# A change to a kernel

A Trainium2 kernel in raw Bass. Each change is traced through the code before it is run; then its result is given, and at the end why.

## The inputs

From the reference program:

~~~python
kernel_name = 'mk_audio_tower_d2_tok_aud1d256_r4_503f62'
~~~

The reference program's inputs, by name, type and shape:

~~~text
x: float32 [64, 8192]
L0_tok_w1: float32 [16, 2, 3]
L0_tok_b1: float32 [16]
L0_tok_g1: float32 [16]
L0_tok_be1: float32 [16]
L0_tok_m1: float32 [16]
L0_tok_v1: float32 [16]
L0_tok_w2: float32 [64, 16, 3]
L0_tok_b2: float32 [64]
L0_tok_g2: float32 [64]
L0_tok_be2: float32 [64]
L0_tok_m2: float32 [64]
L0_tok_v2: float32 [64]
L0_tok_wq: float32 [8, 64]
L0_tok_bq: float32 [8]
L0_tok_wk: float32 [8, 64]
L0_tok_bk: float32 [8]
L0_tok_wv: float32 [64, 64]
L0_tok_bv: float32 [64]
L0_tok_gamma: float32 []
L0_tok_w3: float32 [128, 64, 4]
L0_tok_b3: float32 [128]
L0_tok_g3: float32 [128]
L0_tok_be3: float32 [128]
L0_tok_m3: float32 [128]
L0_tok_v3: float32 [128]
L0_attn_qkv_weight: float32 [192, 64]
L0_attn_qkv_bias: float32 [192]
L0_attn_proj_weight: float32 [64, 64]
L0_attn_proj_bias: float32 [64]
L0_attn_bias_table: float32 [255, 8]
L0_ffn_W_fx: float32 [64, 512]
L0_ffn_b_fx: float32 [512]
L0_ffn_W_x: float32 [64, 512]
L0_ffn_b_x: float32 [512]
L0_ffn_W_slice: float32 [64, 64]
L0_ffn_b_slice: float32 [64]
L0_ffn_W_q: float32 [64, 64]
L0_ffn_W_k: float32 [64, 64]
L0_ffn_W_v: float32 [64, 64]
L0_ffn_W_out: float32 [512, 64]
L0_ffn_b_out: float32 [64]
L0_ffn_temperature: float32 [1, 8, 1, 1]
L1_attn_ln_g: float32 [64]
L1_attn_ln_b: float32 [64]
L1_attn_fwd_w_ih: float32 [192, 64]
L1_attn_fwd_w_hh: float32 [192, 64]
L1_attn_fwd_b_ih: float32 [192]
L1_attn_fwd_b_hh: float32 [192]
L1_attn_rev_w_ih: float32 [192, 64]
L1_attn_rev_w_hh: float32 [192, 64]
L1_attn_rev_b_ih: float32 [192]
L1_attn_rev_b_hh: float32 [192]
L1_attn_gate_w: float32 [64, 128]
L1_attn_gate_b: float32 [64]
L1_attn_out_w: float32 [64, 64]
L1_attn_out_b: float32 [64]
L1_ffn_Wg: float32 [64, 8]
L1_ffn_bg: float32 [8]
L1_ffn_bias: float32 [8]
L1_ffn_W1: float32 [8, 64, 128]
L1_ffn_b1: float32 [8, 128]
L1_ffn_W2: float32 [8, 128, 64]
L1_ffn_b2: float32 [8, 64]
~~~

## The kernel

This version passes the check below. Parts that the changes do not touch are left out, as marked.

~~~python
import numpy as np
import concourse.bass as bass
from concourse import mybir
F32 = mybir.dt.float32
U32 = mybir.dt.uint32
ALU = mybir.AluOpType
ACT = mybir.ActivationFunctionType
X = mybir.AxisListType.X
EPS = 1e-5
B, L, C = 64, 128, 64
NP = B // 2
HEADS, HD = 8, 8
G = 64
E = 8
LEN = 4096
# ... lines 16 to 27 left out
AT, WIDTH = {}, 0
for _n, _w in PARTS:
    AT[_n] = (WIDTH, _w)
# ... lines 31 to 38 left out
def build(nc, xp, consts, out):
    def sb(name, shape, dt=F32):
        return nc.alloc_sbuf_tensor(name, shape, dt)
    def sem(name):
        return nc.alloc_semaphore(name)
    cst = sb("cst", [128, HOME_WIDTH])
    def c(name, a=0, b=None):
        o, w = ON[name]
        return cst[:, o + a:o + (w if b is None else b)]
    eye = c("eye")
    h = sb("h", [128, B, C])
    xc = sb("xc", [128, B, C])
    big1 = sb("big1", [128, 2 * LEN])
    big2 = sb("big2", [128, 2 * LEN])
    pt = [nc.alloc_psum_tensor(f"bank{l}", [128, 4 * 512], F32) for l in range(2)]
    def T(l, k, n=1):
        return pt[l][:, 512 * k:512 * (k + n)]
# ... lines 56 to 59 left out
    half_neg, eps = sb("half_neg", [128, 1]), sb("eps", [128, 1])
    spare = sb("spare", [128, 32])
    one, one_set = sb("one", [128, 1]), sem("one_set")
# ... lines 63 to 66 left out
    conv_loaded, loaded = sem("conv_consts_loaded"), sem("consts_loaded")
    x_loaded = [sem("x_loaded0"), sem("x_loaded1")]
    bn_var, bn_rs, bn_scale, bn_shift = sem("bn_var"), sem("bn_rsqrt"), sem("bn_scale"), sem("bn_shift")
    w_scaled, pads_zero = sem("conv_weights_scaled"), sem("pads_zero")
    c1_sum, c1_max, h1_ready = sem("conv1_sum"), sem("conv1_max"), sem("h1_ready")
    c2_sum, c2_max, h2_ready = sem("conv2_sum"), sem("conv2_max"), sem("h2_ready")
    stored = sem("out_stored")
    b_copy, b_proj, b_q, b_k, b_v = (sem("1b_" + n) for n in ("h2_copied", "projected", "q_ready", "k_ready", "v_ready"))
    b_energy, b_max, b_exp, b_rs, b_norm = (sem("1b_" + n) for n in ("energy", "max", "exp", "rsum", "normed"))
    b_pT, b_pTc, b_att, b_h3, b_c3, b_h = (sem("1b_" + n) for n in ("pT", "pT_copied", "attended", "h3_ready", "conv3", "h_written"))
    gbv_ready = sem("gamma_bv_ready")
    gbv = sb("gbv", [128, 1])
    def big2_bufs(at, cols, n=2):
# ... lines 80 to 85 left out
    JA = 8
# ... lines 87 to 92 left out
    def stage1a_pe(pe):
        def conv1(ii, k):
            j, w, g = ii * 4 + k, k // 2, k % 2
            if g == 0:
                pe.wait_ge(x_loaded[w], ii * 48 + 48)
# ... lines 98 to 103 left out
        def turn(ii, k):
# ... lines 105 to 108 left out
            else:
                pe.wait_ge(c1_max, JA * 4 + 2)
# ... lines 111 to 121 left out
    def stage1a_dve(v):
# ... lines 123 to 129 left out
        def turn(i, g):
            if g == 0:
                max1(i, 1)
                if isinstance(i, int) and i == JA // 2 - 1:
                    v.wait_ge(loaded, 16)
                    setup3_rows_dve(v)
                    nc.vector.tensor_scalar(a_bqs[:, :], c("a_bq"), -HD ** -0.5, None, ALU.mult).then_inc(a_setup, 1)
                    nc.vector.tensor_scalar(c("a_bias"), c("a_bias"), -1.0, None, ALU.mult).then_inc(a_setup, 1)
# ... lines 138 to 150 left out
        nc.vector.tensor_tensor(bn_s[:, 16:80], bn_s[:, 16:80], c("bn_g", 16, 80), ALU.mult).then_inc(bn_scale, 1)
        v.wait_ge(bn_scale, 4)
        w2v = c("w2").rearrange("p (a c) -> p a c", c=64)
        nc.vector.tensor_tensor(w2v, w2v, bn_s[:, 16:80].unsqueeze(1).to_broadcast([128, 2, 64]), ALU.mult).then_inc(w_scaled, 1)
        turns(v, 2, turn)
    def stage1a_act(act):
        def relu1(i, g):
            act.wait_ge(c1_max, i * 8 + (g * 4 + 6))
            for p in range(4):
                raw, to, bias = h1raw[g][32 * p:32 * (p + 1), :], taps[:, 4 * g + p, :], bn_t[32 * p:32 * (p + 1), 0:1]
                nc.scalar.activation(to[0:32, 1:512], raw[:, 0:511], ACT.Relu, bias=bias)
                nc.scalar.activation(to[32:64, :], raw, ACT.Relu, bias=bias)
                nc.scalar.activation(to[64:96, 0:511], raw[:, 1:512], ACT.Relu, bias=bias).then_inc(h1_ready, 1)
        def turn(i, g):
# ... lines 165 to 169 left out
            nc.scalar.activation(h2all[:, bass.ds(i * 8 + 4 * g, 4), :], h2raw[g].rearrange("p (r n) -> p r n", r=4),
                                 ACT.Relu, bias=bn_t[:, 1:2]).then_inc(h2_ready, 1)
# ... lines 172 to 175 left out
    NG = NP // 4
    rowsum, rowsq, rstd = sb("rowsum", [128, B]), sb("rowsq", [128, B]), sb("rstd", [128, B])
    eps_var = sb("eps_var", [128, B])
    squares = [sb(f"squares{k}", [128, 16 * C]) for k in range(2)]
    ln_sum, ln_cent, ln_sq, ln_var, ln_eps, ln_rstd = (sem("ln_" + n) for n in ("sum", "centred", "squared", "var", "eps", "rstd"))
    LN = [0, NG, NG + NP // 2, NG + NP, NG + NP + B // 8]
    def part(t, first, n):
        return t[:, bass.ds(first, n)]
    def centre(v, num, first, n, src):
        nc.vector.tensor_reduce(part(rowsum, first, n), part(src, first, n), X, ALU.add).then_inc(ln_sum, 1)
        v.wait_ge(ln_sum, num)
        nc.vector.scalar_tensor_tensor(part(xc, first, n), part(rowsum, first, n).unsqueeze(2).to_broadcast([128, n, C]), -1.0 / C,
                                       part(src, first, n), ALU.mult, ALU.add).then_inc(ln_cent, 1)
    def square(act, num, first, n, parity):
        act.wait_ge(ln_cent, num)
        act.wait_ge(ln_var, num)
        nc.scalar.activation(squares[parity][:, 0:C * n].rearrange("p (b c) -> p b c", c=C), part(xc, first, n), ACT.Square,
                             scale=C ** -0.5).then_inc(ln_sq, 1)
    def variance(v, num, first, n, parity):
        v.wait_ge(ln_sq, num)
        nc.vector.tensor_reduce(part(rowsq, first, n), squares[parity][:, 0:C * n].rearrange("p (b c) -> p b c", c=C), X, ALU.add).then_inc(ln_var, 1)
    def rsqrt(pool, num, first, n):
        pool.wait_ge(ln_var, num + 2)
        nc.gpsimd.tensor_tensor(part(eps_var, first, n), part(rowsq, first, n), eps[:, 0:1].to_broadcast([128, n]), ALU.add).then_inc(ln_eps, 1)
        pool.wait_ge(ln_eps, num)
        nc.gpsimd.tensor_tensor(part(rstd, first, n), part(eps_var, first, n), half_neg[:, 0:1].to_broadcast([128, n]), ALU.pow).then_inc(ln_rstd, 1)
    def stage1b_pool(pool):
        pool.wait_ge(h2_ready, JA + 2)
# ... lines 204 to 209 left out
    def rstd_of(first, n):
        return rstd[:, bass.ds(first, n)].unsqueeze(2).to_broadcast([128, n, C])
# ... lines 212 to 228 left out
    def stage1b_pe(pe):
        def slot(i, t):
            ig, tg, _ = back8(i, t, 7)
            if there(ig, N1):
                g, part, par = ig * 2 + (tg // 4 + 1), tg % 4, tg // 4
# ... lines 234 to 277 left out
    def stage1b_dve(v):
        def copy(i, t, first=False):
# ... lines 280 to 318 left out
        v.wait_ge(h2_ready, JA + 2)
        for k in range(2):
            nc.vector.memset(h3g[k], 0.0).then_inc(pads_zero, 1)
        copy(0, 0, first=True)
        v.wait_ge(pads_zero, 4)
        pipelined1(v, slot)
    def stage1b_act(act):
        def slot(i, t):
            ig, tg, _ = back8(i, t, 10)
            if tg % 4 == 0 and there(ig, N1):
                act.wait_ge(b_c3, ig * 2 + (tg // 4 + 1))
                nc.scalar.activation(h[:, bass.ds(ig * 16 + 2 * tg, 8), :].rearrange("p (r s) c -> p s r c", s=2),
                                     bank(7).rearrange("p (s r c) -> p s r c", s=2, r=4), ACT.Identity,
                                     bias=bn_t[:, 2:3], scale=bn_s[:, 82:83]).then_inc(b_h, 1)
# ... lines 333 to 340 left out
            if there(ij, N1):
                act.wait_ge(b_max, n)
                for k in range(2):
                    m = nc.scalar.activation(bP[tj % 2][:, 128 * k:128 * (k + 1)], bank(3 + tj % 2)[:, 128 * k:128 * (k + 1)], ACT.Exp,
                                             bias=bmx[tj % 2][:, k:k + 1], accum_out=bsum[tj % 2][:, k:k + 1])
# ... lines 346 to 364 left out
    (a_xs_r, a_t_r, a_xT_r, a_qkv_r, a_q_r, a_v_r, a_k_r, a_kz_r, a_sc_r, a_mx_r, a_e_r, a_rs_r, a_n_r, a_pt_r, a_ptd_r, a_pta_r,
     a_av_r, a_oT_r, a_pr_r, a_h_r) = (sem("2_" + n) for n in (
         "rows", "rowsT", "rowsT_copied", "qkv", "q_ready", "v_ready", "k_ready", "k_spread", "scores", "max", "exp", "rsum", "normed",
         "pT", "pT_copied_by_vector", "pT_copied_by_scalar", "attended", "heads_outT", "projected", "h_written"))
    m_loaded, LOADED7 = sem("more_consts_loaded"), 21 * 16
    a_setup, a_pb_ps, a_pb_r, a_ones = sem("2_constants"), sem("2_pb_product"), sem("2_pb"), sem("2_ones")
    N2 = NP // 2
    def back(i, t, d):
        return (i, t - d) if t >= d else (i - 1, t - d + 8)
    def exists(i, d, last=N2 - 1):
# ... lines 375 to 389 left out
    def stage2_pool(pool):
        def rows(i, l, first=False):
            n = i * 2 + (l + 1)
            hp = h[:, bass.ds(i * 4 + 2 * l, 2), :]
# ... lines 394 to 396 left out
            nc.gpsimd.tensor_tensor(xs[l].rearrange("p (b c) -> p b c", c=C), xc[:, bass.ds(i * 4 + 2 * l, 2), :],
                                    rstd_of(i * 4 + 2 * l, 2), ALU.mult).then_inc(a_xs_r, 1)
        def spread(i, l):
# ... lines 400 to 402 left out
            nc.gpsimd.tensor_tensor(a_kz[l].rearrange("p (h k) -> p h k", h=4), a_k[l].unsqueeze(1).to_broadcast([128, 4, 128]),
                                    a_m4[:, :].unsqueeze(2).to_broadcast([128, 4, 128]), ALU.mult).then_inc(a_kz_r, 1)
        def normed(i, t):
            pool.wait_ge(a_rs_r, i * 8 + (t + 1))
            P = a_P[t % 4].rearrange("p (j k) -> p j k", j=4)
            nc.gpsimd.tensor_tensor(P, P, a_rs[t % 4].unsqueeze(2).to_broadcast([128, 4, 128]), ALU.mult).then_inc(a_n_r, 1)
        def finish(i):
            rsqrt(pool, i + (LN[1] + 1), i * 4, 4)
        def slot(i, t):
# ... lines 412 to 421 left out
            if isinstance(i, int) and i == N2:
                if t == 0:
                    pool.wait_ge(ln_rstd, LN[1] + 1)
                    pool.wait_ge(a_t_r, NP)
# ... lines 426 to 436 left out
    def stage2_pe(pe):
        def rows(i, l):
# ... lines 439 to 441 left out
            nc.tensor.transpose(bank(2)[:, 0:128], xs[l], eye).then_inc(a_t_r, 1)
# ... lines 443 to 462 left out
        def bias(t):
            nc.tensor.matmul(scores_bank(t), eye, c("a_bias", 512, 1024), start=False, stop=True).then_inc(a_sc_r, 1)
# ... lines 465 to 526 left out
    def stage2_act(act):
# ... lines 528 to 530 left out
        def queries(i, l):
            act.wait_ge(a_qkv_r, i * 2 + (l + 1))
            nc.scalar.activation(a_q[l], bank(2)[:, 128:256], ACT.Identity, bias=a_bqs[:, 0:1], scale=-HD ** -0.5).then_inc(a_q_r, 1)
# ... lines 534 to 575 left out
    def stage2_dve(v):
# ... lines 577 to 579 left out
        def slot(i, t):
# ... lines 581 to 606 left out
            if u == 0 and exists(i, -1, N2 - 1):
                v.wait_ge(a_pr_r, i * 2 + (l - 1))
                hp = h[:, bass.ds(i * 4 + (2 * l - 4), 2), :]
                nc.vector.tensor_tensor(hp, hp, bank(3)[:, 128:256].rearrange("p (b c) -> p b c", c=C), ALU.add).then_inc(a_h_r, 1)
# ... lines 611 to 629 left out
    f_still, f_zero = sem("3_ones_and_zeros"), sem("3_weights_zeroed")
    f_dve, f_pe = sem("3_setup_vector"), sem("3_setup_products")
    (f_xs_r, f_xs1_r, f_t_r, f_xT_r, f_lg_r, f_mx_r, f_sub_r, f_exp_r, f_sum_r, f_rs_r, f_w_r, f_wt_r, f_s_r, f_wT_r, f_nr_r, f_nr2_r,
     f_tk_r, f_tt_r, f_tT_r, f_u_r, f_uc_r, f_vw_r, f_vwc_r, f_l_r, f_lmx_r, f_ls_r, f_e_r, f_et_r, f_ET_r, f_zp_r, f_er_r, f_Z_r,
     f_ot_r, f_h_r) = (sem("3_" + n) for n in (
# ... lines 635 to 638 left out
    f_go = sem("3_operands_seen")
# ... lines 640 to 648 left out
    def setup3_rows_dve(v):
# ... lines 650 to 652 left out
        for raw, b, to, at in (("f_fxT", "f_bfxT", fFT, 0), ("f_xT", "f_bxT", fXT, 8)):
            part = fsum[:, at:at + 8]
# ... lines 655 to 658 left out
    def setup3_middle_dve(v):
# ... lines 660 to 665 left out
        step(nc.vector.scalar_tensor_tensor(bs, c("f_bslice")[0:64].unsqueeze(1).to_broadcast([64, 8, 64]), 1.0 / C,
                                            heads(T(0, 2)[0:64, :]), ALU.mult, ALU.add))
        step(nc.vector.tensor_tensor(bs, bs, fti[0:64, :].unsqueeze(2).to_broadcast([64, 8, 64]), ALU.mult))
        bs = heads(fX[64:128, 512:1024])
        step(nc.vector.scalar_tensor_tensor(bs, c("f_bslice")[64:128].unsqueeze(1).to_broadcast([64, 8, 64]), 1.0 / C,
                                            heads(T(0, 3)[64:128, :]), ALU.mult, ALU.add))
        step(nc.vector.tensor_tensor(bs, bs, fti[64:128, :].unsqueeze(2).to_broadcast([64, 8, 64]), ALU.mult))
    def setup3_mixed_dve(v):
# ... lines 674 to 676 left out
        step(nc.vector.tensor_scalar(f_bd[:, :], eye, c("f_bout"), float(C), ALU.mult, ALU.mult))
    def setup3_last_dve(v):
        step = setup3_step(v, [16])
        v.wait_ge(f_pe, 3)
        for s in range(2):
            r = slice(64 * s, 64 * s + 64)
            step(nc.vector.tensor_scalar(fA[r, 512 * s:512 * (s + 1)], T(0, 0)[r, :], 64.0 ** -0.5, None, ALU.mult))
# ... lines 684 to 711 left out
    def pipelined3(engine, slot):
# ... lines 713 to 716 left out
        with engine.Fori(2, N2 - 1) as i:
            for l in range(2):
                slot(i, l)
        for i in (N2 - 1, N2, N2 + 1):
# ... lines 721 to 727 left out
    def stage3_pool(pool, start=None):
        def rows(i, l, n, first=False):
            hp = h[:, bass.ds(i * 4 + 2 * l, 2), :]
            nc.gpsimd.tensor_tensor(hp, hp, f_bo[:, :].rearrange("p (b c) -> p b c", b=2), ALU.add)
            if not first:
                pool.wait_ge(f_t_r, n - 2)
            nc.gpsimd.tensor_tensor(xs[l].rearrange("p (b c) -> p b c", c=C), xc[:, bass.ds(i * 4 + 2 * l, 2), :],
                                    rstd_of(i * 4 + 2 * l, 2), ALU.mult).then_inc(f_xs_r, 1)
        def rows_plus_1(i, l, n):
            pool.wait_ge(f_xs_r, n)
            pool.wait_ge(f_s_r, n)
            nc.gpsimd.tensor_tensor(f_xs1[l].rearrange("p (s c) -> p s c", s=2)[:, :, 0:64], xs[l].rearrange("p (s c) -> p s c", s=2),
                                    one[:, 0:1].unsqueeze(1).to_broadcast([128, 2, 64]), ALU.add).then_inc(f_xs1_r, 1)
        def weights(i, l, n):
            pool.wait_ge(f_rs_r, n)
            for s in range(2):
                w = f_w[l][:, 512 * s:512 * (s + 1)].rearrange("p (h g) -> p h g", g=64)
# ... lines 745 to 771 stand in the diff
            pool.sem_inc(r_go, 1)
            nc.gpsimd.tensor_tensor(hp, hp, c("g_bout").rearrange("p (b c) -> p b c", b=4), ALU.add).then_inc(r_bias, 1)
        def slot(i, l):
            a, b = job(i, l, 1), job(i, l, 2)
            if exists(b[0], 0):
                pool.wait_ge(f_xs1_r, b[2] - 2)
                rows(*b)
            if exists(a[0], 0):
# ... lines 780 to 790 stand in the diff
                rows(0, l, l + 1, first=True)
            rows_plus_1(0, 0, 1)
        elif start == 1:
            weights(0, 0, 1)
        else:
            pipelined3(pool, slot)
    def stage3_pe(pe, start=None):
        def rows(i, l, n):
            bank = T(0, 0) if isinstance(n, int) and n == 1 else T(1, 3)
            pe.wait_ge(f_xs_r, n)
            nc.tensor.transpose(bank[:, 128:256], xs[l], eye).then_inc(f_t_r, 1)
        def logits(i, l, n):
# ... lines 803 to 816 left out
        def weightsT(i, l, n):
            if l or exists(i, -1):
                pe.wait_ge(f_ls_r, n - 1)
            for k in range(8):
                m = nc.tensor.transpose(T(1, k // 4)[:, 128 * (k % 4):128 * (k % 4) + 128], f_w[l][:, 128 * k:128 * k + 128], eye)
                if k % 4 == 3:
                    m.then_inc(f_wt_r, 1)
        def tokensT(i, l, n):
# ... lines 825 to 827 left out
            for k in range(4):
                m = nc.tensor.transpose(T(1, 2)[:, 128 * k:128 * k + 128], f_tk[l][:, 128 * k:128 * k + 128], eye)
            m.then_inc(f_tt_r, 1)
        def mixed(i, l, n):
            pe.wait_ge(f_tT_r, n)
            pe.sem_inc(f_go, 1)
# ... lines 834 to 838 left out
        def values(i, l, n, more):
            if more:
                pe.wait_ge(f_sub_r, n + 1)
                pe.sem_inc(f_go, 1)
# ... lines 843 to 848 left out
        def pairs(i, l, n):
            pe.wait_ge(f_wT_r, n * 2)
            pe.wait_ge(f_uc_r, n)
            pe.sem_inc(f_go, 1)
# ... lines 853 to 857 left out
        def pairsT(i, l, n):
# ... lines 859 to 861 left out
            for k in range(4):
                m = nc.tensor.transpose(T(1, 3)[:, 128 * k:128 * k + 128], f_le[l][:, 128 * k:128 * k + 128], eye)
            m.then_inc(f_et_r, 1)
        def attended(i, l, n):
            pe.wait_ge(f_vwc_r, n)
            pe.wait_ge(f_ET_r, n)
            pe.sem_inc(f_go, 1)
            for s, h, j, p, q, r in PARTS3:
                rows = slice(64 * r, 64 * r + 64)
                o, at = 128 * (2 * s + q) + 64 * p, 72 * (4 * s + 2 * q + p)
                m = nc.tensor.matmul(regions()[64 * p:64 * p + 64, r, 2 * s + q, 0:65], f_ET[l][rows, o:o + 64], f_vw[l][rows, at:at + 65],
# ... lines 873 to 914 left out
    def stage3_act(act, start=None):
        def rowsT(i, l, n):
            bank = T(0, 0) if isinstance(n, int) and n == 1 else T(1, 3)
            act.wait_ge(f_t_r, n)
            nc.scalar.activation(xT[l], bank[:, 128:256], ACT.Identity, bias=one[:, 0:1]).then_inc(f_xT_r, 1)
# ... lines 920 to 925 left out
        def slot(i, l):
# ... lines 927 to 947 left out
            if not l and exists(i, -2):
                square(act, i + (LN[2] - 1), i * 4 - 8, 4, 0)
# ... lines 950 to 956 left out
    def stage3_dve(v, start=None):
        def shifted(i, l, n):
# ... lines 959 to 962 left out
            nc.vector.tensor_tensor(f_w[l].rearrange("p (h g) -> p h g", g=64), lg, f_mx[l].unsqueeze(2).to_broadcast([128, 16, 64]),
# ... lines 964 to 970 left out
        def tokens(i, l, n):
# ... lines 972 to 977 left out
            nc.vector.tensor_tensor(f_tk[l].rearrange("p (j s c) -> p s j c", j=4, s=2), regions()[:, :, :, 0:64],
                                    nr.unsqueeze(3).to_broadcast([128, 2, 4, 64]), ALU.mult).then_inc(f_tk_r, 1)
        def pairs_shifted(i, l, n):
# ... lines 981 to 985 left out
            nc.vector.tensor_tensor(f_le[l].rearrange("p (s j k) -> p s j k", s=2, k=64), pairs,
                                    mx.unsqueeze(3).to_broadcast([128, 2, 4, 64]), ALU.subtract).then_inc(f_ls_r, 1)
        def attended_scaled(i, l, n):
# ... lines 989 to 992 left out
            nc.vector.tensor_tensor(f_Z[l].rearrange("p (x b c) -> p b x c", b=2, c=64), regions()[:, :, :, 0:64],
                                    zr.unsqueeze(3).to_broadcast([128, 2, 4, 64]), ALU.mult).then_inc(f_Z_r, 1)
        def slot(i, l):
# ... lines 996 to 1000 left out
            if exists(xi, 0):
                v.wait_ge(f_ot_r, x)
                hp = h[:, bass.ds(xi * 4 + 2 * xl, 2), :]
                nc.vector.tensor_tensor(hp, hp, T(1, 3)[:, 0:128].rearrange("p (b c) -> p b c", c=C), ALU.add).then_inc(f_h_r, 1)
# ... lines 1005 to 1008 left out
                rrsum(*a)
            if exists(y[0], 0):
                attended_scaled(*y)
            if not l and exists(i, -2):
                variance(v, i + (LN[2] - 1), i * 4 - 8, 4, 0)
            if l and exists(i, -1):
                v.wait_ge(f_h_r, i * 2 + 2)
                centre(v, i + LN[2], i * 4 - 4, 4, h)
        if start == 0:
            shifted(0, 0, 1)
        elif start == 1:
            rsum(0, 0, 1)
# ... lines 1021 to 1069 stand in the diff
        [sb(f"g_{n}{u}", [128, B]) for u in range(2)] for n in ("set", "r", "z", "omz", "t", "t2", "n", "a", "b", "h"))
    (g_setup, g_rp, g_hp, g_zp, g_rr, g_zr, g_tr, g_t2r, g_nr, g_ar, g_br, g_hr, g_yr) = (sem("5_" + n) for n in (
# ... lines 1072 to 1080 stand in the diff
                                 start=start, stop=True, skip_group_check=True)
        return m
    def gru_pe(pe):
        def steps(i, last):
            for st in range(UN):
                u, group, col = st % 2, st // GS, B * (st % GS)
                n = i * UN + st
                R, Z = (T(group, k)[:, col:col + B] for k in range(2))
                HN = T(u, 3)[:, 0:B]
                pe.wait_ge(g_br, n + 1)
                gru_products(R, 0, g_b[1 - u], False)
                gru_products(HN, 2, g_b[1 - u], True)
                pe.wait_ge(g_ar, n + 1)
                gru_products(R, 0, g_a[1 - u], False).then_inc(g_rp, 1)
                gru_products(HN, 2, g_a[1 - u], False).then_inc(g_hp, 1)
                pe.wait_ge(g_hr, n + 1)
                gru_products(Z, 1, g_hs[1 - u], False).then_inc(g_zp, 1)
                more = st % GS < 6 and not (last and group == 1)
                if more:
                    gru_x(st % GS // 2, st % 2, 1 - group, i * UN + GS * (group + 1))
                nc.tensor.matmul(T(1 - u, 3)[:, 128:384 if more else 512], c("g_hh", 0, 128), c("m_w1", 0, 256 if more else 384),
                                 start=True, stop=True, skip_group_check=True)
        for gate in range(3):
            for half in range(2):
                gru_x(gate, half, 0, 0)
        with pe.Fori(0, L // UN - 1) as i:
            steps(i, False)
        steps(L // UN - 1, True)
    def gru_act(act):
        with act.Fori(0, L // UN) as i:
            for st in range(UN):
                u, n = st % 2, i * UN + (st + 1)
                group, col = st // GS, B * (st % GS)
                act.wait_ge(g_rp, n)
                nc.scalar.activation(g_r[u][:, :], T(group, 0)[:, col:col + B], ACT.Sigmoid, bias=g_bias[:, 0:1]).then_inc(g_rr, 1)
                act.wait_ge(g_zp, n)
                nc.scalar.activation(g_z[u][:, :], T(group, 1)[:, col:col + B], ACT.Sigmoid, bias=g_bias[:, 1:2])
                nc.scalar.activation(g_omz[u][:, :], T(group, 1)[:, col:col + B], ACT.Sigmoid, bias=g_nbz[:, 0:1], scale=-1.0).then_inc(g_zr, 1)
                act.wait_ge(g_t2r, n)
                nc.scalar.activation(g_n[u][:, :], g_t2[u][:, :], ACT.Tanh, bias=c("g_bih", 2, 3)).then_inc(g_nr, 1)
    def gru_dve(v):
        with v.Fori(0, L // UN) as i:
            for st in range(UN):
                u, n = st % 2, i * UN + (st + 1)
                group, col = st // GS, B * (st % GS)
                v.wait_ge(g_hp, n)
                v.wait_ge(g_rr, n)
                nc.vector.scalar_tensor_tensor(g_t[u][:, :], T(u, 3)[:, 0:B], c("g_bhh", 2, 3), g_r[u][:, :], ALU.add, ALU.mult).then_inc(g_tr, 1)
                v.wait_ge(g_tr, n)
                nc.vector.tensor_tensor(g_t2[u][:, :], T(group, 2)[:, col:col + B], g_t[u][:, :], ALU.add).then_inc(g_t2r, 1)
                v.wait_ge(g_zr, n)
                v.wait_ge(g_hr, n)
                v.wait_ge(g_yr, n)
                nc.vector.tensor_tensor(g_b[u][:, :], g_z[u][:, :], g_hs[1 - u][:, :], ALU.mult).then_inc(g_br, 1)
                v.wait_ge(g_nr, n)
                nc.vector.tensor_tensor(g_a[u][:, :], g_omz[u][:, :], g_n[u][:, :], ALU.mult).then_inc(g_ar, 1)
                v.wait_ge(g_ar, n + 1)
                nc.vector.tensor_tensor(g_hs[u][:, :], g_a[u][:, :], g_b[u][:, :], ALU.add).then_inc(g_hr, 1)
    def gru_pool(pool):
        with pool.Fori(0, L // UN) as i:
            for st in range(UN):
                u = st % 2
# ... lines 1143 to 1149 stand in the diff
    o_p, o_g, o_c, o_r, o_o, o_h = (sem("6_" + n) for n in ("products", "gate", "gated", "reverse", "projected", "h_written"))
    gate_diff = cst[:, ON["g_gate"][0]:ON["g_gate"][0] + 128]
    N6 = NJ4 // 4
    def pipelined6(engine, slot):
        for q in range(4):
            slot(0, q)
        with engine.Fori(1, N6 - 1) as i:
            for q in range(4):
                slot(i, q)
        for q in range(4):
            slot(N6 - 1, q)
        for q in range(2):
            slot(N6, q)
    def stage6_pe(pe):
        def products(i, q):
            nc.tensor.matmul(T(q // 2, q % 2), gate_diff, ys[:, :, bass.ds(i * 16 + 4 * q, 4)].rearrange("p t b -> p b t"),
                             start=True, stop=True).then_inc(o_p, 1)
        def slot(i, q):
# ... lines 1168 to 1171 left out
            if there(i, N6):
                n, l = i * 4 + (q + 1), q % 2
                pe.wait_ge(o_h, n)
                pe.wait_ge(o_r, n)
                pe.wait_ge(o_c, n + 2)
                for b in range(4):
                    m = nc.tensor.matmul(T(l, 2)[:, 64 * b:64 * b + 64], cb[l][:, 128 * b:128 * b + 128], c("g_out"), start=True, stop=True)
                m.then_inc(o_o, 1)
# ... lines 1180 to 1188 left out
    def stage6_act(act):
        def slot(i, q):
            if there(i, N6):
                n, l = i * 4 + (q + 1), q % 2
                act.wait_ge(o_p, n)
                act.wait_ge(o_c, n)
                nc.scalar.activation(gg[l], T(q // 2, q % 2)[0:64, :], ACT.Sigmoid, bias=c("g_bgate")[0:64]).then_inc(o_g, 1)
                act.wait_ge(o_o, n)
                nc.scalar.activation(cb[l][64:128, :].rearrange("p (b t) -> p b t", b=4),
                                     ys[64:128, :, bass.ds(i * 16 + 4 * q, 4)].rearrange("p t b -> p b t"), ACT.Identity).then_inc(o_r, 1)
            if q == 1 and there(i if not isinstance(i, int) else i - 1, N6):
                square(act, i * 2 + LN[3], i * 16 - 8, 8, 1)
            if q == 3 and there(i, N6):
                square(act, i * 2 + (LN[3] + 1), i * 16, 8, 0)
# ... lines 1203 to 1209 left out
    def stage6_dve(v):
        def slot(i, q):
            before = there(i if not isinstance(i, int) else i - 1, N6)
            if there(i, N6):
                n, l = i * 4 + (q + 1), q % 2
                v.wait_ge(o_o, n)
                v.wait_ge(o_g, n)
                nc.vector.tensor_tensor(cb[l][0:64, :], T(q // 2, q % 2)[64:128, :], gg[l], ALU.mult).then_inc(o_c, 1)
            if (q and there(i, N6)) or (q == 0 and before):
                v.wait_ge(o_o, i * 4 + (q + 2))
                hp = h[:, bass.ds(i * 16 + (4 * q - 4), 4), :]
                nc.vector.tensor_tensor(hp, hp, T((q + 1) % 2, 2)[:, 0:256].rearrange("p (b c) -> p b c", c=C), ALU.add).then_inc(o_h, 1)
            if q == 0 and before:
                v.wait_ge(o_h, i * 4 + 2)
                centre(v, i * 2 + LN[3], i * 16 - 8, 8, h)
            if q == 2 and there(i, N6):
                v.wait_ge(o_h, i * 4 + 4)
                centre(v, i * 2 + (LN[3] + 1), i * 16, 8, h)
            if q == 1 and before:
                variance(v, i * 2 + LN[3], i * 16 - 8, 8, 1)
            if q == 3 and there(i, N6):
                variance(v, i * 2 + (LN[3] + 1), i * 16, 8, 0)
            if isinstance(i, int) and i == N6 - 1 and q == 1:
                first = [0]
# ... lines 1234 to 1248 left out
    (m_xs_r, m_t_r, m_xT_r, m_lg_r, m_d_r, m_wt_r, m_cw_r, m_ct_r, m_cT_r, m_step, m_hp, m_ra, m_yp, m_y_r, m_acc_r, m_hacc_r,
     m_b2_r, m_hb_r, m_h_r) = (
        sem("7_" + n) for n in ("rows", "rowsT", "rowsT_copied", "gate_logits", "top_diff", "top_weights", "combine", "combineT",
                                "combineT_copied", "gate_steps", "hidden", "relu", "expert_out", "expert_weighted", "experts_added",
                                "h_experts_added", "bias2", "h_bias_added", "h_written"))
    m_setup_ps, m_setup = sem("7_centred_products"), sem("7_centred")
    m_made = sem("7_bias_tables")
    mean_of = sb("mean_of", [128, 128])
    STEPS7 = 23
    def setup7_pe(pe):
        pe.wait_ge(m_made, MADE7)
        pe.wait_ge(m_setup, 3)
# ... lines 1261 to 1265 left out
    def setup7_dve(v):
        v.wait_ge(m_setup_ps, 1)
        for k in range(2):
            nc.vector.tensor_copy(c("m_w1", 512 * k, 512 * (k + 1)), T(0, 1 + k)).then_inc(m_setup, 1)
        nc.vector.tensor_copy(c("m_g"), T(0, 3)[:, 0:16]).then_inc(m_setup, 1)
# ... lines 1271 to 1282 left out
    def stage7_pool(pool, start=False):
        def rows(J, l):
            if not isinstance(J, int) or J >= 2:
                pool.wait_ge(m_t_r, J - 1)
            nc.gpsimd.tensor_tensor(m_xs[l].rearrange("p (b c) -> p b c", c=C), xc[:, bass.ds(J * 8, 8), :],
                                    rstd_of(J * 8, 8), ALU.mult).then_inc(m_xs_r, 1)
        def job(J, l):
# ... lines 1290 to 1300 left out
            hp = h[:, bass.ds(J * 8, 8), :]
            nc.gpsimd.tensor_tensor(hp, hp, m_acc[l].rearrange("p (b c) -> p b c", c=C), ALU.add).then_inc(m_hacc_r, 1)
# ... lines 1303 to 1323 left out
    def combineT7_pe(pe, J, l, bank):
        pe.wait_ge(m_cw_r, J + 1)
        nc.tensor.matmul(bank[0:64, 128:256], m_cw[l], eye, start=True, stop=True).then_inc(m_ct_r, 1)
    def rowsT7_act(act, J, l, bank):
# ... lines 1328 to 1330 left out
        nc.scalar.activation(m_xT[l], bank, ACT.Identity, bias=one[:, 0:1]).then_inc(m_xT_r, 1)
# ... lines 1332 to 1341 left out
    def first7_pe(k):
# ... lines 1343 to 1345 left out
        elif k == 1:
            pe.wait_ge(m_setup, 6)
# ... lines 1348 to 1358 left out
    def stage7_pe(pe):
        def first(J, l, g):
# ... lines 1361 to 1402 left out
        pe.wait_ge(o_h, NJ4 + 2)
# ... lines 1404 to 1460 left out
    def stage7_dve(v):
        def weighted(J, l, e):
# ... lines 1463 to 1473 left out
            w = m_cw[l].rearrange("p (b e) -> p b e", e=8)[:, :, e:e + 1].to_broadcast([128, 8, 64])
            nc.vector.tensor_tensor(m_ye[e % 4].rearrange("p (b c) -> p b c", c=C), out_bank(e).rearrange("p (b c) -> p b c", c=C), w,
                                    ALU.mult).then_inc(m_y_r, 1)
        def bias(J):
            v.wait_ge(m_b2_r, J + 1)
            hp = h[:, bass.ds(J * 8, 8), :]
            nc.vector.tensor_tensor(hp, hp, T(1, 3).rearrange("p (b c) -> p b c", c=C), ALU.add).then_inc(m_hb_r, 1)
        def last(J, l):
            v.wait_ge(m_y_r, J * 8 + 8)
            v.wait_ge(m_hacc_r, J + 1)
            hp = h[:, bass.ds(J * 8, 8), :]
            nc.vector.tensor_tensor(hp, hp, m_ye[3].rearrange("p (b c) -> p b c", c=C), ALU.add).then_inc(m_h_r, 1)
        def job(J, l):
# ... lines 1487 to 1490 left out
            if not isinstance(J, int) or J:
                last(J - 1, 1 - l)
# ... lines 1493 to 1496 left out
            bias(J)
# ... lines 1498 to 1504 left out
        last(NJ7 - 1, 1)
    m_bg, m_bg_r = sb("m_bgs", [128, 64]), sem("7_gate_bias")
    def experts7_load(sp):
        def at(name, a, n):
            o = AT[name][0] + a
            return slice(o, o + n)
        sp.wait_ge(m_made, 2)
        o = AT["a_p"][0]
        for k in range(8):
            sp.dma_start(a_pp[32 * (k % 4):32 * (k % 4) + 8, 64 * (k // 4):64 * (k // 4) + 64],
                         consts[8 * k:8 * k + 8, o:o + 64]).then_inc(m_loaded, 16)
        for name, n in (("iota", 8), ("m_b1", 8), ("m_w2", 512)):
            sp.dma_start(c(name), consts[:, at(name, 0, n)]).then_inc(m_loaded, 16)
        for s in range(2):
            r = slice(64 * s, 64 * s + 64)
            sp.dma_start(c("m_w1")[r], consts[r, at("m_w1", 1024 * s, 1024)]).then_inc(m_loaded, 16)
        for b in range(8):
            sp.dma_start(c("m_b2", 64 * b, 64 * b + 64)[8 * b:8 * b + 8],
                         consts[0:1, at("m_b2", 0, 512)].rearrange("p (e c) -> (p e) c", e=8)).then_inc(m_loaded, 16)
    def setup7_pool(pool):
        pool.wait_ge(loaded, 16)
        pool.wait_ge(m_loaded, LOADED7)
        for k in range(2):
            nc.gpsimd.tensor_tensor(c("m_bd", 512 * k, 512 * k + 512).rearrange("p (e h) -> p e h", e=4),
                                    eye.unsqueeze(1).to_broadcast([128, 4, 128]),
                                    c("m_b1", 4 * k, 4 * k + 4).unsqueeze(2).to_broadcast([128, 4, 128]), ALU.mult).then_inc(m_made, 1)
    def setup7_centre_dve(v):
        nc.vector.memset(c("centre"), 0.0).then_inc(m_setup, 1)
        v.wait_ge(m_setup, 1)
        for s in range(2):
            r = slice(64 * s, 64 * s + 64)
            nc.vector.tensor_scalar(c("centre", 64 * s, 64 * s + 64)[r], eye[r, r], -1.0 / C, None, ALU.add).then_inc(m_setup, 1)
    MADE7 = 5
    with nc.Block() as block:
        @block.sync
        def _(sp):
            front = AT["eye"][0]
            sp.dma_start(cst[:, 0:front], consts[:, 0:front]).then_inc(conv_loaded, 16)
            for i in range(JA // 2):
                if i >= 2:
                    sp.wait_ge(c1_max, 8 * (i - 1) + 2)
                for t in range(3):
                    sp.dma_start(xin[i % 2][32 * t:32 * (t + 1), :], xp[i, :, t:t + LEN]).then_inc(x_loaded[i % 2], 16)
                if i == 1:
# ... lines 1549 to 1554 stand in the diff
            sp.wait_ge(stored, 16 * NJ7)
        @block.gpsimd
        def _(pool):
            nc.gpsimd.memset(a_pp[:, :], 0.0).then_inc(m_made, 1)
# ... lines 1559 to 1564 stand in the diff
            nc.gpsimd.tensor_scalar(bn_s[:, :], c("bn_v"), EPS, None, ALU.add).then_inc(bn_var, 1)
            pool.wait_ge(bn_var, 2)
            for a, b in ((0, 16), (80, 83), (16, 80)):
                nc.gpsimd.tensor_tensor(bn_s[:, a:b], bn_s[:, a:b], half_neg[:, 0:1].to_broadcast([128, b - a]), ALU.pow).then_inc(bn_rs, 1)
            for t in (fA, fB, fX):
                nc.gpsimd.memset(t[:, :], 0.0).then_inc(f_zero, 1)
            setup7_pool(pool)
            stage1b_pool(pool)
            pool.wait_ge(ln_rstd, LN[1])
            stage2_pool(pool)
# ... lines 1575 to 1582 stand in the diff
            pool.wait_ge(ln_rstd, LN[3] + 1)
            stage7_pool(pool, start=True)
            with pool.Fori(1, NJ4 // 2) as i:
                rsqrt(pool, i + (LN[3] + 1), i * 8, 8)
            pool.wait_ge(ln_rstd, LN[4])
            stage7_pool(pool)
        @block.vector
        def _(v):
# ... lines 1591 to 1597 stand in the diff
            v.wait_ge(bn_rs, 1)
            nc.vector.tensor_tensor(bn_s[:, 0:16], bn_s[:, 0:16], c("bn_g", 0, 16), ALU.mult).then_inc(bn_scale, 1)
            v.wait_ge(bn_scale, 2)
            nc.vector.tensor_tensor(w1s[:, :].rearrange("p (a c) -> p a c", c=16), c("w1").rearrange("p (a c) -> p a c", c=16),
                                    bn_s[:, 0:16].unsqueeze(1).to_broadcast([128, 16, 16]), ALU.mult).then_inc(w_scaled, 1)
            v.wait_ge(bn_rs, 2)
            nc.vector.tensor_tensor(bn_s[:, 80:83], bn_s[:, 80:83], c("bn_g", 80, 83), ALU.mult).then_inc(bn_scale, 1)
            v.wait_ge(bn_scale, 3)
            nc.vector.tensor_tensor(bn_t[:, :], bn_t[:, :], bn_s[:, 80:83], ALU.mult).then_inc(bn_shift, 1)
            v.wait_ge(bn_shift, 1)
            nc.vector.tensor_tensor(bn_t[:, :], bn_t[:, :], c("bn_be"), ALU.add).then_inc(bn_shift, 1)
            stage1a_dve(v)
            nc.vector.tensor_scalar(gbv[:, :], c("bv"), c("gamma"), None, ALU.mult).then_inc(gbv_ready, 1)
# ... lines 1611 to 1615 left out
            setup3_last_dve(v)
            for l in range(2):
                nc.vector.memset(a_v[l], 0.0).then_inc(a_ones, 1)
            v.wait_ge(a_setup, 3)
            stage2_dve(v)
            v.wait_ge(a_h_r, NP + 3)
            v.wait_ge(f_still, 4)
            stage3_dve(v)
            for u in range(2):
                nc.vector.memset(g_hs[u][:, :], 0.0).then_inc(g_setup, 1)
            nc.vector.memset(g_a[1][:, :], 0.0).then_inc(g_ar, 1)
            nc.vector.memset(g_b[1][:, :], 0.0).then_inc(g_br, 1)
            nc.vector.tensor_tensor(g_bias[:, :], c("g_bih"), c("g_bhh"), ALU.add).then_inc(g_setup, 1)
# ... lines 1629 to 1636 stand in the diff
            stage7_dve(v)
        @block.tensor
        def _(pe):
            stage1a_pe(pe)
            pe.wait_ge(loaded, 16)
            pe.wait_ge(h2_ready, JA + 2)
            nc.tensor.matmul(T(1, 3)[:, 0:128], c("a_bv"), c("a_p"), start=True, stop=True).then_inc(a_pb_ps, 1)
            setup3_middle_pe(pe)
            stage1b_pe(pe)
            setup3_last_pe(pe)
            pe.wait_ge(a_pb_r, 1)
            pe.wait_ge(b_h, NG + 1)
            stage2_pe(pe)
# ... lines 1650 to 1659 stand in the diff
            stage6_pe(pe)
            stage7_pe(pe)
        @block.scalar
        def _(act):
            stage1a_act(act)
            act.wait_ge(loaded, 16)
            stage1b_act(act)
            act.wait_ge(a_ones, 2)
            act.wait_ge(a_setup, 2)
            stage2_act(act)
            act.wait_ge(f_still, 4)
            act.wait_ge(one_set, 1)
            stage3_act(act)
            act.wait_ge(f_h_r, NP + 2)
# ... lines 1674 to 1679 left out
def lay_out(w):
    big = np.zeros((128, WIDTH), np.float32)
    def put(name, a):
        a = np.asarray(a, np.float32)
        o, n = AT[name]
# ... lines 1685 to 1695 left out
    put("eye", np.eye(128))
# ... lines 1697 to 1708 left out
    for n, part in (("v", "v"), ("g", "g")):
        a1, a2, a3 = (np.asarray(w[f"L0_tok_{part}{k}"]) for k in (1, 2, 3))
        put("bn_" + n, np.concatenate([rows(a1), rows(a2), col(np.tile(a1, 8)), col(np.tile(a2, 2)), col(a3)], 1))
    for n, part in (("b", "b"), ("m", "m"), ("be", "be")):
        a1, a2, a3 = (np.asarray(w[f"L0_tok_{part}{k}"]) for k in (1, 2, 3))
# ... lines 1714 to 1761 left out
    put("g_lng", col(np.tile(w[a + "ln_g"], 2)))
    put("g_lnb", col(np.tile(w[a + "ln_b"], 2)))
# ... lines 1764 to 1799 left out
~~~

## The check

Each version is built for the chip and then run in the instruction-level simulator with its race detector on. The run must end, and the outputs must be finite and agree with the reference within bounds. A version can fail by a data race, a semaphore race, a deadlock, NaN or inf, wrong values, a read of memory that it has not written, or a refusal by the build. The simulator fills memory that was never written with NaN and refuses most reads of bytes that still belong to an earlier tile.

## Change 1, to the kernel above

~~~diff
--- before.py
+++ after.py
@@ -745,27 +745,25 @@
                 nc.gpsimd.tensor_tensor(w, w, f_rs[l][:, 8 * s:8 * s + 8].unsqueeze(2).to_broadcast([128, 8, 64]), ALU.mult).then_inc(f_w_r, 1)
         def second_norm(i):
             first = (i - 2) * 4
-            q, r = part(rstd2, first, 4), part(rstd, first, 4)
-            for k in range(2):
-                if k == 0:
-                    pool.wait_ge(ln_rstd, i + (LN[2] - 1))
-                else:
-                    pool.wait_ge(r_n2, i * 5 - 9)
-                    pool.sem_inc(r_go, 1)
-                nc.gpsimd.tensor_tensor(q, part(rowsq, first, 4) if k == 0 else q, r, ALU.mult).then_inc(r_n2, 1)
-            pool.wait_ge(r_n2, i * 5 - 8)
-            pool.sem_inc(r_go, 1)
-            nc.gpsimd.tensor_tensor(q, q, eps[:, 0:1].to_broadcast([128, 4]), ALU.add).then_inc(r_n2, 1)
-            pool.wait_ge(r_n2, i * 5 - 7)
+            q = part(rstd2, first, 4)
+            pool.wait_ge(ln_var, i + (LN[2] + 1))
+            nc.gpsimd.tensor_tensor(q, part(rowsq, first, 4), eps2[:, 0:1].to_broadcast([128, 4]), ALU.add).then_inc(r_n2, 1)
+            pool.wait_ge(r_n2, i * 2 - 3)
             pool.sem_inc(r_go, 1)
             nc.gpsimd.tensor_tensor(q, q, half_neg[:, 0:1].to_broadcast([128, 4]), ALU.pow).then_inc(r_n2, 1)
-            pool.wait_ge(r_n2, i * 5 - 6)
+        def twice_normed(i):
+            first = (i - 2) * 4
+            pool.wait_ge(r_n2, i * 2 - 2)
+            pool.wait_ge(r_x1_r, i - 1)
             pool.sem_inc(r_go, 1)
-            nc.gpsimd.tensor_tensor(q, q, r, ALU.mult).then_inc(r_n2, 1)
+            rows = part(xc, first, 4)
+            nc.gpsimd.tensor_tensor(rows, rows, part(rstd2, first, 4).unsqueeze(2).to_broadcast([128, 4, C]), ALU.mult).then_inc(r_dup, 1)
+        def once_normed(i):
+            first = (i - 2) * 4
+            pool.wait_ge(ln_rstd, i + (LN[2] - 1))
+            nc.gpsimd.tensor_tensor(r_x1, part(xc, first, 4), rstd_of(first, 4), ALU.mult).then_inc(r_x1_r, 1)
         def residual(i):
-            first = (i - 2) * 4
-            hp = part(h, first, 4)
-            nc.gpsimd.tensor_tensor(r_x1, part(xc, first, 4), rstd_of(first, 4), ALU.mult).then_inc(r_x1_r, 1)
+            hp = part(h, (i - 2) * 4, 4)
             pool.wait_ge(r_x1_r, i - 1)
             nc.gpsimd.tensor_tensor(hp, hp, r_x1, ALU.add).then_inc(r_res, 1)
             pool.wait_ge(r_res, i - 1)
@@ -780,11 +778,18 @@
                 rows_plus_1(*a)
             if exists(a[0], 0):
                 weights(*a)
+            last = isinstance(i, int) and i > N2
             if not l and exists(i, -2):
+                second_norm(i)
+                if last:
+                    residual(i - 1)
                 rsqrt(pool, i + (LN[2] - 1), i * 4 - 8, 4)
-                second_norm(i)
             if l and exists(i, -2):
-                residual(i)
+                once_normed(i)
+                if not last:
+                    twice_normed(i)
+                if last or not isinstance(i, int) or i < N2:
+                    residual(i)
         if start == 0:
             pool.wait_ge(f_dve, SETUP3)
             for l in range(2):
@@ -1021,49 +1026,39 @@
             rrsum(0, 0, 1)
         else:
             pipelined3(v, slot)
-    xg = big1[:, :].rearrange("p (t b) -> p t b", b=B)
+    xg = big1[:, 0:32 * L].rearrange("p (t q) -> p t q", q=32)
     ys = big2[:, :].rearrange("p (t b) -> p t b", b=B)
     r_x1_r, r_res, r_bias, r_n2 = sem("4_normed"), sem("4_residual"), sem("6_bias_added"), sem("4_second_norm_steps")
     r_go = sem("4_step_seen")
     rstd2, r_x1 = sb("rstd2", [128, B]), squares[1][:, 256:512].rearrange("p (b c) -> p b c", b=4)
-    r_dup, r_t, r_xgf, r_xgr = sem("4_rows"), sem("4_rowsT"), sem("4_forward"), sem("4_reverse")
-    r_rows = [squares[k][:, 0:256].rearrange("p (b c) -> p b c", b=4) for k in range(2)]
+    r_dup, r_t, r_xg, r_last_r = sem("4_rows"), sem("4_rowsT"), sem("4_x_ready"), sem("4_last_rows")
+    r_last = squares[0][:, 512:768].rearrange("p (b c) -> p b c", b=4)
     NJ4 = B // 4
-    def stage4_pool(pool):
-        with pool.Fori(0, NJ4 // 2) as i:
-            for l in range(2):
-                n = i * 2 + (l + 1)
-                pool.wait_ge(r_t, n)
-                nc.gpsimd.tensor_tensor(r_rows[l], xc[:, bass.ds(i * 8 + 4 * l, 4), :], rstd2[:, bass.ds(i * 8 + 4 * l, 4)].unsqueeze(2).to_broadcast([128, 4, C]), ALU.mult).then_inc(r_dup, 1)
-    def stage4_pe(pe):
-        with pe.Fori(0, NJ4 // 2) as i:
-            for l in range(2):
-                n = i * 2 + (l + 1)
-                pe.wait_ge(r_dup, n)
-                pe.wait_ge(r_xgf, n)
-                pe.wait_ge(r_xgr, n)
-                for b in range(4):
-                    for d in range(2):
-                        to = T(l, 0)[64 * d:64 * d + 64, 128 * b:128 * b + 128]
-                        if b == 0 or d:
-                            m = nc.tensor.matmul(to, r_rows[l][:, b, :], eye, start=True, stop=True)
-                        else:
-                            nc.tensor.transpose(to, r_rows[l][:, b, :], eye)
-                m.then_inc(r_t, 1)
+    eps2, g_lng2 = sb("eps2", [128, 1]), sb("g_lng2", [128, 1])
+    g_ihs = sb("g_ih_exchanged", [128, 3 * 128])
+    def stage4_pe(pe, groups):
+        for g in groups:
+            pe.wait_ge(r_dup, 9 + min(g, 6))
+            if g == 7:
+                pe.wait_ge(r_last_r, 2)
+            if g >= 4:
+                pe.wait_ge(r_xg, g - 3)
+            for k in range(4):
+                q = 4 * g + k
+                to = T(1, g % 4)[:, 128 * k:128 * k + 128]
+                nc.tensor.transpose(to[0:64, :], xc[:, q, :], eye)
+                m = nc.tensor.matmul(to[64:128, :], r_last[:, k, :] if g == 7 else xc[:, 32 + q, :], eye[:, ::-1], start=True, stop=True)
+            m.then_inc(r_t, 1)
     def stage4_act(act):
-        with act.Fori(0, NJ4 // 2) as i:
-            for l in range(2):
-                act.wait_ge(r_t, i * 2 + (l + 3))
-                nc.scalar.activation(xg[0:64, :, bass.ds(i * 8 + 4 * l, 4)].rearrange("p t b -> p b t"),
-                                     T(l, 0)[0:64, :].rearrange("p (b t) -> p b t", b=4), ACT.Identity,
-                                     bias=c("g_lnb")[0:64], scale=c("g_lng")[0:64]).then_inc(r_xgf, 1)
+        act.wait_ge(r_last_r, 1)
+        for g in range(8):
+            act.wait_ge(r_t, g + 1)
+            nc.scalar.activation(xg[:, :, 4 * g:4 * g + 4].rearrange("p t q -> p q t"), T(1, g % 4).rearrange("p (q t) -> p q t", q=4),
+                                 ACT.Identity, bias=c("g_lnb"), scale=g_lng2[:, 0:1]).then_inc(r_xg, 1)
     def stage4_dve(v):
-        with v.Fori(0, NJ4 // 2) as i:
-            for l in range(2):
-                v.wait_ge(r_t, i * 2 + (l + 3))
-                nc.vector.tensor_scalar(xg[64:128, :, bass.ds(i * 8 + 4 * l, 4)].rearrange("p t b -> p b t"),
-                                        T(l, 0)[64:128, :].rearrange("p (b t) -> p b t", b=4)[:, :, ::-1],
-                                        c("g_lng")[64:128], c("g_lnb")[64:128], ALU.mult, ALU.add).then_inc(r_xgr, 1)
+        nc.vector.tensor_scalar(g_lng2[:, :], c("g_lng"), (1.0 + EPS) ** -0.5, None, ALU.mult).then_inc(r_last_r, 1)
+        v.wait_ge(r_n2, NP)
+        nc.vector.tensor_tensor(r_last, xc[:, B - 4:B, :], rstd2[:, B - 4:B].unsqueeze(2).to_broadcast([128, 4, C]), ALU.mult).then_inc(r_last_r, 1)
     UN = 16
     g_bias, g_nbz = sb("g_bias", [128, 3]), sb("g_nbz", [128, 1])
     g_set, g_r, g_z, g_omz, g_t, g_t2, g_n, g_a, g_b, g_hs = (
@@ -1072,9 +1067,12 @@
         "setup", "r_sum", "hn_sum", "z_sum", "r", "z", "gated", "n_sum", "n", "a", "b", "h", "stored"))
     GS = 8
     def gru_x(gate, half, group, first):
-        w = 64 * GS // 2
-        nc.tensor.matmul(T(group, gate)[:, w * half:w * (half + 1)], c("g_ih", 128 * gate, 128 * gate + 128),
-                         big1[:, bass.ds(first * B + w * half, w)], start=(half == 0), stop=True, skip_group_check=True)
+        to = T(group, gate)[:, 256 * half:256 * half + 256].rearrange("c (t s q) -> c t s q", s=2, q=32)
+        for s in range(2):
+            at = first + 4 * half if s == 0 else (-1) * first + (L - 4 - 4 * half)
+            x = big1[:, bass.ds(at * 32, 128)].rearrange("c (t q) -> c t q", q=32)
+            w = c("g_ih", 128 * gate, 128 * gate + 128) if s == 0 else g_ihs[:, 128 * gate:128 * gate + 128]
+            nc.tensor.matmul(to[:, ::-1, 1, :] if s else to[:, :, 0, :], w, x, start=(half == 0 and s == 0), stop=True, skip_group_check=True)
     def gru_products(to, gate, state, start):
         for d in range(2):
             m = nc.tensor.matmul(to[64 * d:64 * d + 64, :], c("g_hh", 128 * gate + 64 * d, 128 * gate + 64 * d + 64), state[:, :],
@@ -1143,7 +1141,8 @@
                 t = i * UN + st
                 pool.wait_ge(g_ar, t + 2)
                 nc.gpsimd.tensor_tensor(big2[0:64, bass.ds(t * B, B)], g_a[u][0:64, :], g_b[u][0:64, :], ALU.add)
-                nc.gpsimd.tensor_tensor(big2[64:128, bass.ds((i * (-UN) + (L - 1 - st)) * B, B)], g_a[u][64:128, :], g_b[u][64:128, :],
+                a, b = (g[u][64:128, :].rearrange("p (s q) -> p s q", s=2)[:, ::-1, :] for g in (g_a, g_b))
+                nc.gpsimd.tensor_tensor(big2[64:128, bass.ds((i * (-UN) + (L - 1 - st)) * B, B)].rearrange("p (s q) -> p s q", s=2), a, b,
                                         ALU.add).then_inc(g_yr, 1)
     gg = [big1[0:64, 512 * l:512 * (l + 1)] for l in range(2)]
     cb = [big1[:, 1024 + 512 * l:1024 + 512 * (l + 1)] for l in range(2)]
@@ -1549,6 +1548,10 @@
                     same = AT["m_w1"][0]
                     sp.dma_start(cst[:, front:same], consts[:, front:same]).then_inc(loaded, 16)
                     experts7_load(sp)
+            sp.wait_ge(x_loaded[0], JA // 4 * 48)
+            o = AT["g_ih"][0]
+            for s in range(2):
+                sp.dma_start(g_ihs[64 * s:64 * s + 64, :], consts[64 - 64 * s:128 - 64 * s, o:o + 384]).then_inc(x_loaded[0], 16)
             with sp.Fori(0, NJ7) as j:
                 sp.wait_ge(m_h_r, j + 1)
                 sp.dma_start(out[bass.ds(j * 8, 8), :, :].rearrange("b l c -> l b c"), h[:, bass.ds(j * 8, 8), :]).then_inc(stored, 16)
@@ -1559,6 +1562,7 @@
             nc.gpsimd.memset(c("m_b2"), 0.0).then_inc(m_made, 1)
             nc.gpsimd.memset(mean_of[:, :], 1.0 / C).then_inc(m_made, 1)
             nc.gpsimd.memset(half_neg[:, :], -0.5)
+            nc.gpsimd.memset(eps2[:, :], EPS * EPS / (1.0 + EPS))
             nc.gpsimd.memset(eps[:, :], EPS).then_inc(bn_var, 1)
             nc.gpsimd.memset(one[:, :], 1.0).then_inc(one_set, 1)
             pool.wait_ge(conv_loaded, 16)
@@ -1575,8 +1579,7 @@
             pool.wait_ge(ln_rstd, LN[2])
             pool.wait_ge(f_still, 4)
             stage3_pool(pool)
-            pool.wait_ge(r_n2, NP // 2 * 5)
-            stage4_pool(pool)
+            pool.wait_ge(r_bias, NP // 2)
             pool.wait_ge(f_h_r, NP + 2)
             gru_pool(pool)
             rsqrt(pool, LN[3] + 1, 0, 8)
@@ -1591,7 +1594,7 @@
             nc.vector.memset(taps[0:32, :, 0:1], 0.0).then_inc(pads_zero, 1)
             nc.vector.memset(taps[64:96, :, 511:512], 0.0).then_inc(pads_zero, 1)
             for k, (credited, n) in enumerate(((c1_max, 2), (c2_max, 4), (h1_ready, 8), (h2_ready, 2), (b_h3, 1), (b_h, 1), (ln_var, 2), (a_h_r, 3), (a_oT_r, 2), (f_h_r, 2), (f_s_r, 2),
-                                               (r_t, 2), (r_xgf, 2), (r_xgr, 2), (g_yr, 2), (o_h, 2), (o_c, 2), (o_o, 2))):
+                                               (g_yr, 2), (o_h, 2), (o_c, 2), (o_o, 2))):
                 nc.vector.memset(spare[:, k:k + 1], 0.0).then_inc(credited, n)
             v.wait_ge(conv_loaded, 16)
             nc.vector.tensor_tensor(bn_t[:, :], c("bn_b"), c("bn_m"), ALU.subtract).then_inc(bn_scale, 1)
@@ -1629,8 +1632,8 @@
             nc.vector.tensor_tensor(m_bg[:, :], c("m_bg"), c("m_bias"), ALU.add).then_inc(m_bg_r, 1)
             v.wait_ge(g_setup, 3)
             nc.vector.tensor_scalar(g_nbz[:, :], g_bias[:, 1:2], -1.0, None, ALU.mult).then_inc(g_hr, 1)
+            stage4_dve(v)
             setup7_dve(v)
-            stage4_dve(v)
             gru_dve(v)
             v.wait_ge(r_bias, NP // 2)
             stage6_dve(v)
@@ -1650,10 +1653,12 @@
             pe.wait_ge(a_h_r, NP + 3)
             stage3_pe(pe)
             pe.wait_ge(f_h_r, NP + 2)
+            stage4_pe(pe, range(7))
             setup7_pe(pe)
-            stage4_pe(pe)
-            pe.wait_ge(r_xgf, NJ4 + 2)
-            pe.wait_ge(r_xgr, NJ4 + 2)
+            stage4_pe(pe, range(7, 8))
+            pe.wait_ge(x_loaded[0], JA // 4 * 48 + 32)
+            pe.wait_ge(r_xg, 8)
+            pe.wait_ge(m_setup, 6)
             gru_pe(pe)
             pe.wait_ge(g_yr, L + 2)
             pe.wait_ge(g_hr, L + 1)
~~~

### Trace

1. Hunks in order.
- Pool stage 3: `second_norm` shrinks to two steps on `rstd2` (`r_n2` 5 to 2 per group). New `twice_normed` (in place on `xc`, `r_dup`) and `once_normed` (`r_x1`, `r_x1_r`). `residual` is split off.
- Pool `slot`: new order, with `last` special cases.
- Stage 4: `xg` becomes [128, t, 32]. New `r_xg`, `r_last_r`, `r_last` in `squares[0][:, 512:768]`, `eps2`, `g_lng2`, `g_ihs`. Banks T(1,0..3) are used and the Pool part goes.
- `gru_x`: two matmuls per half, one with a reversed output.
- `gru_pool`: reverse half stored with its two 32-batch halves exchanged.
- SP: two DMAs into `g_ihs` on `x_loaded[0]`.
- Pool: memset of `eps2`; the end wait becomes `r_bias`.
- DVE: credits of `r_t`, `r_xgf`, `r_xgr` removed; `stage4_dve` now precedes `setup7_dve`.
- PE: stage 4 split around `setup7_pe`; new waits.

2. Algebra. The old factor was r·(v·r²+e)^-0.5 with r²=1/(v+e), which is (v(1+e)+e²)^-0.5. The new one is (v+e²/(1+e))^-0.5, times (1+e)^-0.5 in `g_lng2`. `eps2` holds `EPS * EPS / (1.0 + EPS)`. The two are equal.

3. Counts in stage 3. LN = [0, 8, 24, 40, 48] and N2 = 16. Groups come at i=2..17. `second_norm` waits `ln_var >= i+25`, the same value that `rsqrt(pool, i+23)` waits for through `num + 2`, so `rowsq` is ready. `r_n2`: i=2 waits 1 then 2; i=9 waits 15 then 16; i=17 waits 31 and ends at 32. `twice_normed(i)` waits `2i-2`, which matches.

4. Does the in-place write of `xc` overtake a reader? The value that it overwrites, written by `centre`, has as readers `square` on ScalarE (done before `ln_var`) and `once_normed`, waited through `r_x1_r >= i-1`. `centre` in the same slot writes group i-1, a different range. No reader is left unguarded.

5. Ends of the pipeline. i=15: once, twice, residual(15). i=16: once, twice, no residual. i=17, l=0: `residual(16)` waits `r_x1_r >= 15`, and reads `r_x1` before `once_normed(17)` overwrites it; its `r_res` wait of 15 completes the read. i=17, l=1: once, residual(17), no twice. So `r_dup` ends at 15, and residual runs 16 times, making `r_bias` 16 = NP//2. This assumes the left-out tail of `pipelined3` still runs both l, as its Fori does.

6. Does PE read rows that are normalised? g=0 waits `r_dup >= 9`, reading groups 0 and 8. g=3 waits 12, groups 3 and 11. g=6 waits 15, groups 6 and 14. g=7 takes group 7 and `r_last`, waiting `r_last_r >= 2`. DVE makes `r_last` after `r_n2 >= 32`, so `rstd2[60:64]` is final, and the same chain covers its own `centre` write. The increment to 1 publishes `g_lng2`, for which ScalarE waits. The printed `squares` users in stage 3 touch 0:256 of buffer 0 and 256:512 of buffer 1; stage 6 touches 0:512 and later.

7. Banks. T(1, g%4): g=4 waits `r_xg >= 1`, g=7 waits 4, so each bank is reused after its read. The first fill follows `f_h_r >= NP+2`, the end of the chain through stage 3's products. `setup7_dve` reads T(0,1), T(0,2), T(0,3), and `gru_pe` overwrites those. The old guard, DVE's later stage 4, is gone. The new `pe.wait_ge(m_setup, 6)` meets 3 centring increments plus 2 plus 1, so it takes them all. ScalarE's last read is closed by `r_xg >= 8`.

8. Could the new DVE order deadlock? `stage4_dve` waits only for Pool's stage 3, whose inputs come from work DVE has finished. `setup7_pe` waits for earlier memsets and centring. PE g=7 waits for DVE, which does not need `setup7_pe` until afterwards. There is no cycle. With credits removed, `r_t` is waited as g+1, from zero.

9. Written bits. In stage 4 each matmul to partitions 64:128 has `start=True`; the Trainium skill on PSUM says this clears bits, not data, over bank times quadrants. Nothing accumulates, so earlier columns stand. In `gru_x` only half 0, s=0 clears the bank; the other three writes have disjoint columns with clear bits and overwrite, setting them. `gru_products` with False then accumulates. That is sound for both groups.

10. Layout. Partitions 0:64 of `xg` at position p hold x[q, p]; `eye[:, ::-1]` gives output column t the row 127-t, so 64:128 hold x[32+q, 127-p]. s=0 at p=t with `g_ih`: forward q, reverse 32+q. s=1 at p=127-t with exchanged weights: reverse q from 0:64, forward 32+q from 64:128. Forward columns are natural, reverse columns swapped, and Pool's `[:, ::-1, :]` swaps them back into `ys`. The state and products are column-wise, so the order is consistent.

11. Time reversal and bounds. at = 124 - first - 4·half, and input row j belongs to step first+4·half+3-j; `to[:, ::-1, 1, :]` places it there. first=0, half=0: rows 124..127 to steps 3..0. Last, first=120, half=1: at=0. All stay in 0:4096. The output has 128 elements in one bank. The reversed output and reversed moving operand are legal in form: one partition dim and signed element steps; the Trainium skill names no ban on a negative step for PE.

12. `g_ihs`. s=0 loads rows 64:128 into 0:64, s=1 the reverse. If no left-out line alters `c("g_ih")` on chip, both weights agree. `x_loaded[0]` gets 2 loads of 48 = 96; SP waits 96 before issuing, so no earlier wait (at most 96) can be met by these increments. PE waits 96+32 = 128, the full total of both, as the Trainium skill on DMA requires.

13. Tail. `gru_pool` writes `big2` after `f_h_r`. Stage 6 `centre` rewrites `xc` on DVE after `r_bias` and after gru products, themselves behind `r_t` and `r_xg`. `eps2` is set on Pool before the `eps` memset whose increment is waited. Semaphore names stay equal in number; SBUF grows about 1.5 KiB, a total that cannot be formed.

14. Forecast. No fault follows from the printed lines. The riskiest new access is the in-place `xc` write beside its readers, closed by `pool.wait_ge(r_x1_r, i - 1)`. After it comes the bank reuse in `gru_pe`, closed by `pe.wait_ge(m_setup, 6)`. Residual doubt rests on the reversed PSUM output and on left-out aliases of `squares[0][:, 512:768]`. The version is expected to pass.

Verdict before the run: it passes the check (chance of passing: 84 in 100).

### Result

The version passed the check.

## Why change 1 passed

A near version read memory that it had not written, or went out of bounds:

~~~text
RuntimeError: Attempt to read data for sbuf tensor eps2 (id: 36) accessed memory that's uninitialized
~~~

From that version to this one:

~~~diff
--- before.py
+++ after.py
@@ -1563,4 +1563,5 @@
             nc.gpsimd.memset(mean_of[:, :], 1.0 / C).then_inc(m_made, 1)
             nc.gpsimd.memset(half_neg[:, :], -0.5)
+            nc.gpsimd.memset(eps2[:, :], EPS * EPS / (1.0 + EPS))
             nc.gpsimd.memset(eps[:, :], EPS).then_inc(bn_var, 1)
             nc.gpsimd.memset(one[:, :], 1.0).then_inc(one_set, 1)
@@ -1579,4 +1580,5 @@
             pool.wait_ge(f_still, 4)
             stage3_pool(pool)
+            pool.wait_ge(r_bias, NP // 2)
             pool.wait_ge(f_h_r, NP + 2)
             gru_pool(pool)
~~~

The rule comes from the message: a `tensor_tensor` read of SBUF bytes never written stops the run in the simulator. `second_norm` now adds `eps2[:, 0:1].to_broadcast([128, 4])` to `rowsq`, and `eps2` is a new buffer made by `sb("eps2", [128, 1])`. Its only printed writer is `nc.gpsimd.memset(eps2[:, :], EPS * EPS / (1.0 + EPS))`. The near version lacked that line, and its message names `eps2`. The memset stands in Pool's opening code, ahead of the `eps` memset that carries `then_inc(bn_var, 1)`. Pool's `pool.wait_ge(bn_var, 2)` follows, long before stage 3. Writer and reader are both Pool instructions over all 128 partitions from partition 0.

The near version also lacked `pool.wait_ge(r_bias, NP // 2)` after `stage3_pool(pool)`. Its message says nothing about that line, so its effect is not run separately.

The other places hold by counts. `r_n2` reaches 32, which `v.wait_ge(r_n2, NP)` asks. `twice_normed` runs for i=2 to 16, so `r_dup` reaches 15, and the last group reaches PE through `r_last`. `residual` runs 16 times. `pe.wait_ge(m_setup, 6)` keeps `gru_pe` off the T(0,1) to T(0,3) banks until `setup7_dve` has read them.

The trace in hindsight. The forecast was right. Step 13 names the line that the near version shows to be decisive: `eps2` is written before the `eps` memset whose increment is waited. Steps 3 to 7 close the reordered Pool work and the bank reuse, and their counts recompute: 25 + i, 32, 15, 16 and 3 + 2 + 1. Steps 9 to 12 also recompute. Step 5 rested on the left-out tail of `pipelined3`, step 10 on the left-out layout of `g_ih`, step 12 on left-out lines not altering `c("g_ih")`, and step 6 spoke only for printed users of `squares`. The pass settles those doubts, and the reversed PSUM output, for build and simulator. It settles nothing about the chip.

To carry over. When a rewrite folds a constant into a new buffer such as `eps2`, find the line that fills that buffer and the wait that orders it before the first read, as well as checking the algebra.
